# Transformer layer: attention over convolved keys, then routed expert feed-forward

A Trainium2 kernel in raw Bass for eight cores, and a series of changes to it. Each change is traced through the code, then its result is given.

For each of two batches of 2048 tokens, `a_stats`, `a_norm` and `a_transpose` normalise 128-row tiles and bring them through the two `xnb` buffers and PSUM into `xnT`, from which `conv` and `project` make queries, and keys and values at half length. `attention` walks 32 pairs P of query block and head pair, with 8 key chunks kc each: TensorE computes scores and sums, ScalarE the exponentials, VectorE the reciprocal into `rc` and the scaling, while the `side` functions slip router, loading and weight work between the steps. `ffn` then runs 19 tiles of 256 tokens through the weights of each tile's expert, with rows gathered and scattered by indirect DMA. Every instruction goes into one of five engine queues through `E.emit`; the order between instructions rests on semaphore counts captured at emission, with steps of 1 for compute instructions and 16 for DMAs.

## The inputs

The reference program's inputs, by name, type and shape, before any split over the cores:

~~~text
L0_attn_x: float32 [16, 2048, 1024]
L0_attn_q_w: float32 [1024, 1024]
L0_attn_q_b: float32 [1024]
L0_attn_k_w: float32 [1024, 1024]
L0_attn_k_b: float32 [1024]
L0_attn_v_w: float32 [1024, 1024]
L0_attn_v_b: float32 [1024]
L0_attn_conv_w: float32 [1024, 1, 3]
L0_attn_conv_b: float32 [1024]
L0_attn_out_w: float32 [1024, 1024]
L0_attn_out_b: float32 [1024]
L0_ffn_W_router: float32 [1024, 4]
L0_ffn_W1: float32 [4, 1024, 4096]
L0_ffn_b1: float32 [4, 4096]
L0_ffn_Wo: float32 [4096, 1024]
L0_ffn_bo: float32 [1024]
L0_ffn_ln_gamma: float32 [1024]
L0_ffn_ln_beta: float32 [1024]
~~~

## The kernel

This version passes the check below. Parts that the changes do not touch are left out, as marked.

~~~python
import numpy as np
import contextlib
import concourse.bass as bass
import concourse.mybir as mybir
from concourse.bass_utils import run_bass_kernel_spmd
F32 = mybir.dt.float32
BF16 = mybir.dt.bfloat16
I32 = mybir.dt.int32
U8 = mybir.dt.uint8
AF = mybir.ActivationFunctionType
ALU = mybir.AluOpType
AX = mybir.AxisListType
N_CORES = 8
D = 1024
CC = 8
NE = 4
NIS = 8
NH = 16
HP = NH // 2
LN1_EPS = 1e-5
LN2_EPS = 1e-12
ENGS = ("sync", "scalar", "vector", "tensor", "gpsimd")
class Sem:
    def __init__(self, handle, name):
        self.h = handle
        self.name = name
        self.n = 0
class Emitter:
    def __init__(self):
        self.ops = {e: [] for e in ENGS}
    def emit(self, eng, fn, waits=(), incs=()):
        ws = tuple((s, v) for (s, v) in waits if v and v > 0)
        for s, k in incs:
            s.n += k
        self.ops[eng].append((fn, ws, tuple(incs)))
    def run(self, eng_name, eng):
        for fn, waits, incs in self.ops[eng_name]:
            for s, v in waits:
                eng.wait_ge(s.h, v)
            instr = fn(eng) if fn is not None else None
            for s, k in incs:
                instr.then_inc(s.h, k)
def pack_inputs(inputs):
    f = np.ascontiguousarray
    d = {}
    def packT(w):
        return f(w.T.reshape(CC, 128, D).transpose(1, 0, 2).reshape(128, CC * D))
# ... lines 48 to 58 left out
    w1 = np.asarray(inputs["L0_ffn_W1"], np.float32)
    d["w1"] = f(w1.reshape(NE, CC, 128, NIS, 512).transpose(0, 3, 2, 1, 4)
                .reshape(NE * NIS, 128, CC * 512))
    b1 = np.asarray(inputs["L0_ffn_b1"], np.float32)
    d["b1"] = f(b1.reshape(NE, 32, 128).transpose(0, 2, 1).reshape(NE * 128, 32))
    wo = np.asarray(inputs["L0_ffn_Wo"], np.float32)
    d["wo"] = f(wo.reshape(NIS, 4, 128, D).transpose(0, 2, 1, 3).reshape(NIS, 128, 4 * D))
    d["rows"] = f(np.stack([
        np.asarray(inputs["L0_ffn_ln_gamma"], np.float32),
        np.asarray(inputs["L0_ffn_ln_beta"], np.float32),
        np.asarray(inputs["L0_attn_out_b"], np.float32),
        np.asarray(inputs["L0_ffn_bo"], np.float32),
        np.asarray(inputs["L0_attn_v_b"], np.float32),
    ], axis=0))
    d["eye"] = np.eye(128, dtype=np.float32)
    d["tri"] = f(np.triu(np.ones((128, 128), np.float32), 1))
    return d
class Tok:
    def __init__(self):
        self.bank = {i: [] for i in range(8)}
        self.store = []
def build_nc(seq=2048, nb=2, debug=False):
    NT = seq // 128
    KEYS = seq // 2
    NKC = KEYS // 128
    NQB = seq // 512
    NTOK = nb * seq
    TILE = 256
    NJ = (NTOK + NE * (TILE - 1)) // TILE
    NSL = NJ * (TILE // 128)
    NW1SLOT = 6
    NPAIR = NQB * HP
    nc = bass.Bass("TRN2", target_bir_lowering=False)
    def din(name, shape, dt=F32):
        return nc.dram_tensor(name, shape, dt, kind="ExternalInput").ap()
    def dint(name, shape, dt):
        return nc.dram_tensor(name, shape, dt, kind="Internal").ap()
    x_d = din("x", [NTOK, D])
    out_d = nc.dram_tensor("out", [NTOK, D], F32, kind="ExternalOutput").ap()
    qwT_d, kwT_d, vwT_d, owT_d = [din(n, [128, CC * D]) for n in ("qwT", "kwT", "vwT", "owT")]
    qb_d, kb_d = din("qb", [128, CC]), din("kb", [128, CC])
    convw_d, convb_d = din("convw", [128, CC * 3]), din("convb", [128, CC])
    wr_d = din("wr", [NE, D])
    w1_d = din("w1", [NE * NIS, 128, CC * 512])
    b1_d = din("b1", [NE * 128, 32])
    wo_d = din("wo", [NIS, 128, 4 * D])
    rows_d = din("rows", [5, D])
    tri_d, eye_d = din("tri", [128, 128]), din("eye", [128, 128])
    scrW1 = dint("scrW1", [NE * NIS * 128, CC * 512], BF16)
    xn_d = dint("xn_d", [NTOK + 128, D], F32)
    xnb_d = dint("xnb_d", [NTOK + 128, D], BF16)
    xa_d = dint("xa_d", [NTOK + 128, D], F32)
    st = contextlib.ExitStack()
    def sb(name, shape, dt):
        return st.enter_context(nc.sbuf_tensor(name, shape, dt))
    def mksem(name):
        return Sem(st.enter_context(nc.semaphore(name)), name)
    sCONST, sCAST, sROW, sRT, sRT2 = [mksem(n) for n in ("sCONST", "sCAST", "sROW", "sRT", "sRT2")]
    sWQ, sWK, sWV, sWO, sWR, sVB = [mksem(n) for n in ("sWQ", "sWK", "sWV", "sWO", "sWR", "sVB")]
    sX = [mksem(f"sX{i}") for i in range(4)]
    sXN = [mksem(f"sXN{i}") for i in range(4)]
    sXNB = [mksem(f"sXNB{i}") for i in range(2)]
    sSTL = [mksem(f"sSTL{i}") for i in range(3)]
    sSTS = [mksem(f"sSTS{i}") for i in range(3)]
    sW1 = [mksem(f"sW1_{i}") for i in range(6)]
    sWo = [mksem(f"sWo{i}") for i in range(NIS)]
    sB1 = [mksem(f"sB1_{i}") for i in range(2)]
    sXB = [mksem(f"sXB{i}") for i in range(3)]
    sXG = [mksem(f"sXG{i}") for i in range(2)]
    sXA = [mksem(f"sXA{i}") for i in range(2)]
    sYO = [mksem(f"sYO{i}") for i in range(2)]
    sT, sSC, sV, sG = mksem("sT"), mksem("sSC"), mksem("sV"), mksem("sG")
    own = {"tensor": sT, "scalar": sSC, "vector": sV, "gpsimd": sG}
    E = Emitter()
    K = Tok()
    def op(eng, fn, waits=(), inc=True):
        E.emit(eng, fn, waits=list(waits), incs=[(own[eng], 1)] if inc else [])
        return (own[eng], own[eng].n)
    def dma(eng, fn, sem, waits=()):
        E.emit(eng, fn, waits=list(waits), incs=[(sem, 16)])
        return (sem, sem.n)
# ... lines 140 to 158 left out
    def place(name, shape, dt, off):
        with contextlib.ExitStack() as c:
            if off:
                c.enter_context(nc.sbuf_tensor("pad_" + name, [128, off], U8))
            return c.enter_context(nc.sbuf_tensor(name, shape, dt))
    def bank(name, shape, dt, at):
        with contextlib.ExitStack() as c:
            if at:
                c.enter_context(nc.psum_tensor("pad_" + name, [128, at * 512], F32))
            return c.enter_context(nc.psum_tensor(name, shape, dt))
    KB = 1024
    O_QT, O_KT, O_V, O_OW, O_QW, O_VW, O_KW, O_ROWS = [k * KB for k in (0, 32, 48, 64, 80, 96, 112, 128)]
    O_XNT = 144 * KB
    O_XNB = O_XNT + 2 * 8320
    O_P = O_XNB + 4 * KB
    O_OTP = O_P + 8 * KB
    O_RC = O_OTP + 16 * KB
    O_STG = O_RC + 2 * KB
# ... lines 177 to 204 left out
    m_ones = op("vector", lambda v: v.memset(ones64[:, :], 1.0))
    def load_w(dst, src, sem, waits=()):
        return dma("gpsimd", lambda g: g.dma_start(dst[:, :], src[:, :]), sem, waits)
    W = {}
    ring = {"n": 0, "free": [[], [], [], []], "xnb": [[], []]}
    tile_in = {}
    xn_at, xnb_at, xnt_at = {}, {}, {}
    q_last, kv_last, conv_last = {}, {}, {}
    def a_load(gt):
        s_ = ring["n"] % 4
        ring["n"] += 1
        m = dma("sync", lambda s, s_=s_: s.dma_start(row[s_][:, :], x_d[gt * 128:(gt + 1) * 128, :]),
                sX[s_], ring["free"][s_])
        tile_in[gt] = [s_, m]
    def a_stats(gt):
        s_, m = tile_in[gt]
        for h in range(2):
            m2 = op("vector", lambda v, h_=h: v.bn_stats(
                lst[:, s_, 6 * h_:6 * h_ + 6], row[s_][:, h_ * 512:(h_ + 1) * 512]), [m])
        m = op("vector", lambda v: v.bn_aggr(lmv[:, s_, :], lst[:, s_, :]), [m2])
        m = op("vector", lambda v: v.tensor_scalar(
            lrs[:, s_, 0:1], lmv[:, s_, 1:2], LN1_EPS, None, op0=ALU.add), [m])
        m = op("gpsimd", lambda g: g.tensor_tensor(
            lrs[:, s_, 1:2], lrs[:, s_, 0:1], mhalf[:, 0:1], op=ALU.pow), [m])
        tile_in[gt].append(m)
    def a_norm(gt):
        s_, _, m = tile_in[gt]
        x2 = gt % 2
        m = op("vector", lambda v: v.tensor_scalar(
            lrs[:, s_, 2:3], lmv[:, s_, 0:1], lrs[:, s_, 1:2], -1.0, op0=ALU.mult, op1=ALU.mult), [m])
        m1 = op("scalar", lambda s: s.activation(
            row[s_][:, :], row[s_][:, :], AF.Identity, bias=lrs[:, s_, 2:3], scale=lrs[:, s_, 1:2]), [m])
        xn_at[gt] = dma("sync", lambda s: s.dma_start(xn_d[gt * 128:(gt + 1) * 128, :], row[s_][:, :]),
                        sXN[s_], [m1])
        m2 = op("scalar", lambda s: s.copy(xnb[x2][:, :], row[s_][:, :]), [m1] + ring["xnb"][x2])
        xnb_at[gt] = dma("sync", lambda s: s.dma_start(xnb_d[gt * 128:(gt + 1) * 128, :], xnb[x2][:, :]),
                         sXNB[x2], [m2])
        ring["free"][s_] = [xn_at[gt], m2]
        tile_in[gt].append(m2)
    def a_transpose(gt, at):
        b, t = divmod(gt, NT)
        blk, q = t // 4, t % 4
        x2, dst = gt % 2, xnT[(t // 4) % 2]
        gb = b * NQB + blk
        m2 = tile_in[gt][3]
        for cc in range(CC):
            m = op("tensor", lambda t_, c=cc: t_.transpose(
                ps_t[at][:, c, :], xnb[x2][:, c * 128:(c + 1) * 128], eye_bf[:, :]),
                ([m2, m_const] + K.bank[at]) if cc == 0 else [], inc=cc == CC - 1)
        ring["xnb"][x2] = [m, xnb_at[gt]]
        w = [m]
        if gb >= 2:
            w.append(q_last[gb - 2])
        me = op("vector", lambda v: v.tensor_copy(dst[:, :, 8 + q * 128:8 + (q + 1) * 128], ps_t[at][:, :, :]), w)
        K.bank[at] = [me]
        if q == 3:
            xnt_at[gb] = me
    qev, kev, vev = {}, {}, {}
    s_last, pv_last = {}, {}
    qr = [0]
    def acc_bank():
        r = qr[0] % 4
        qr[0] += 1
        return r
    xd_free = [[], []]
    conv_m = {}
    def conv(b, blk, cc):
        x = xnT[blk % 2]
        i = cc % 2
        gb = b * NQB + blk
        w = [xnt_at[gb], m_const]
        if cc == 0:
            if blk == 0:
                conv_m["edge", gb] = op("vector", lambda v: v.memset(x[:, :, 7:8], 0.0), w)
            else:
                conv_m["edge", gb] = op("vector", lambda v: v.tensor_copy(
                    x[:, :, 7:8], xnT[(blk - 1) % 2][:, :, 519:520]), w)
            w = w + xd_free[blk % 2] + ([pv_last[b - 1]] if b else [])
        w.append(conv_m["edge", gb])
        m = op("vector", lambda v: v.tensor_scalar(
            ctmp[2 * i][:, :], x[:, cc, 7:518:2], convw_sb[:, 3 * cc:3 * cc + 1], convb_sb[:, cc:cc + 1],
            op0=ALU.mult, op1=ALU.add), w)
        m = op("vector", lambda v: v.scalar_tensor_tensor(
            ctmp[2 * i + 1][:, :], x[:, cc, 8:519:2], convw_sb[:, 3 * cc + 1:3 * cc + 2], ctmp[2 * i][:, :],
            op0=ALU.mult, op1=ALU.add), [m])
        conv_m[gb] = op("vector", lambda v: v.scalar_tensor_tensor(
            xd[blk % 2][:, cc, :], x[:, cc, 9:520:2], convw_sb[:, 3 * cc + 2:3 * cc + 3], ctmp[2 * i + 1][:, :],
            op0=ALU.mult, op1=ALU.add), [m])
    def q_group(b, blk, oc):
        gb = b * NQB + blk
        r = acc_bank()
        for cc in range(CC):
            m = op("tensor", lambda t, c=cc: t.matmul(
                ps_q[r][:, :], qw[:, c * D + oc * 128:c * D + (oc + 1) * 128], xnT[blk % 2][:, c, 8:520],
                start=(c == 0), stop=(c == CC - 1)),
                ([W["q"], xnt_at[gb]] + K.bank[r]) if cc == 0 else [], inc=cc == CC - 1)
        q_last[gb] = m
        w = [m, m_const] + ([s_last[(b - 1, blk)]] if b else [])
        qev[(b, blk)] = op("scalar", lambda s: s.activation(
            qT[:, blk, oc, :], ps_q[r][:, :], AF.Identity, bias=qb_sb[:, oc:oc + 1]), w)
        K.bank[r] = [qev[(b, blk)]]
    def k_group(b, blk, oc):
        gb = b * NQB + blk
        r = acc_bank()
        for cc in range(CC):
            m = op("tensor", lambda t, c=cc: t.matmul(
                ps_q[r][:, 0:256], kw[:, c * D + oc * 128:c * D + (oc + 1) * 128], xd[blk % 2][:, c, :],
                start=(c == 0), stop=(c == CC - 1)),
                ([W["k"], conv_m[gb]] + K.bank[r]) if cc == 0 else [], inc=cc == CC - 1)
        kv_last["k", gb] = m
        w = [m, m_const] + ([s_last[(b - 1, NQB - 1)]] if b else [])
        kev[(b, blk)] = op("scalar", lambda s: s.activation(
            kT[:, oc, blk * 256:(blk + 1) * 256], ps_q[r][:, 0:256], AF.Identity, bias=kb_sb[:, oc:oc + 1]), w)
        K.bank[r] = [kev[(b, blk)]]
    def v_group(b, blk, kt, oh):
# ... lines 320 to 332 left out
        K.bank[r] = [vev[(b, blk)]]
    def project(b, order, todo):
        W["vb"] = dma("sync", lambda s: s.dma_start(vb_bc[:, :], rows_d[4:5, :].broadcast_to([128, D])), sVB,
                      [pv_last[b - 1]] if b else [])
        for kind, blk in order:
            for i in range(4 if kind == "v" else 8):
                for fn in todo.get((kind, blk, i), []):
                    fn()
                if kind == "q":
                    q_group(b, blk, i)
                elif kind == "k":
                    k_group(b, blk, i)
                else:
                    v_group(b, blk, i // 2, i % 2)
        for e in range(NE):
            W["wr"] = dma("sync", lambda s, e_=e: s.dma_start(
                wrb[:, e_, :], wr_d[e_:e_ + 1, :].broadcast_to([128, D])), sWR,
                [kv_last["k", b * NQB + NQB - 1]])
    def router(b):
        got = {}
        def fetch(t):
            s_ = ring["n"] % 4
            ring["n"] += 1
            gt = b * NT + t
            got[t] = (s_, dma("sync", lambda s: s.dma_start(row[s_][:, :], xn_d[gt * 128:(gt + 1) * 128, :]),
                              sX[s_], ring["free"][s_] + [xn_at[gt]]))
        for t in range(3):
            fetch(t)
        for t in range(NT):
            if t + 3 < NT:
                fetch(t + 3)
            s_, m = got[t]
            for e in range(NE):
                me = op("vector", lambda v, s_=s_, e_=e, t_=t: v.scalar_tensor_tensor(
                    dump[:, :], row[s_][:, :], 1.0, wrb[:, e_, :], op0=ALU.mult, op1=ALU.mult,
                    accum_out=lg[:, t_ * NE + e_:t_ * NE + e_ + 1]), [m, W["wr"], q_last[(b + 1) * NQB - 1], (sV, sV.n)])
                ring["free"][s_] = [me]
                yield True
        K.router = me
        for e in range(NE):
            dst = masks_all[:, b * NT * NE + e:(b + 1) * NT * NE:NE]
            first = True
            for j in range(NE):
                if j == e:
                    continue
                cmp_ = ALU.is_gt if j < e else ALU.is_ge
                to = dst if first else mtmp[:, :]
                m = op("vector", lambda v, to_=to, e_=e, j_=j, c_=cmp_: v.tensor_tensor(
                    to_, lg[:, e_:NT * NE:NE], lg[:, j_:NT * NE:NE], op=c_), [(sV, sV.n)])
                if not first:
                    m = op("vector", lambda v, d_=dst: v.tensor_tensor(d_, d_, mtmp[:, :], op=ALU.mult), [m])
                first = False
            yield True
        K.masks = m
    cast = {"n": 0}
    stn = [0]
    stg_free = [[], [], []]
    out_x = {}
    otp_at, op_last = {}, {}
    def load_out_x(gt):
        s_ = stn[0] % 3
        stn[0] += 1
        out_x[gt] = (s_, dma("sync", lambda s: s.dma_start(stg[s_][:, :], x_d[gt * 128:(gt + 1) * 128, :]),
                             sSTL[s_], stg_free[s_]))
    def out_unit(b, qb, u, si):
        tt, oh = divmod(u, 2)
        gt = b * NT + qb * 4 + tt
        for oc in range(CC):
            m = op("tensor", lambda t, o=oc: t.matmul(
                ps_a[si][:, :], otp[qb % 2][:, o, tt * 128:(tt + 1) * 128],
                ow[:, o * D + oh * 512:o * D + (oh + 1) * 512], start=(o == 0), stop=(o == CC - 1)),
                ([otp_at[(b, qb)], W["o"]] + K.bank[4 + 2 * si]) if oc == 0 else [], inc=oc == CC - 1)
        op_last[(b, qb)] = m
        s_, mx = out_x[gt]
        m = op("vector", lambda v: v.tensor_tensor(
            stg[s_][:, oh * 512:(oh + 1) * 512], ps_a[si][:, :], stg[s_][:, oh * 512:(oh + 1) * 512], op=ALU.add),
            [m, mx])
        K.bank[4 + 2 * si] = [m]
        if oh == 1:
            K.store.append((b, gt, s_, m))
    def flush_stores():
        for b, gt, s_, m in K.store:
            stg_free[s_] = [dma("sync", lambda s, g_=gt, s_=s_: s.dma_start(
                xa_d[g_ * 128:(g_ + 1) * 128, :], stg[s_][:, :]), sSTS[s_], [m])]
            if gt + 3 < (b + 1) * NT:
                load_out_x(gt + 3)
        K.store = []
    def attention(b, side):
        NG = NPAIR * NKC
# ... lines 422 to 424 left out
        def scores(g):
            P, kc = divmod(g, NKC)
            qb, hp = divmod(P, HP)
            w = [e_at[g - 2]] if g >= 2 else K.bank[2 * (g % 2)] + K.bank[2 * (g % 2) + 1]
            if hp == 0 and kc == 0:
                w = w + [qev[(b, qb)]]
            if g < NKC:
                w = w + [kev[(b, kc // 2)]]
            for h in range(2):
                m = op("tensor", lambda t, h_=h: t.matmul(
                    ps_s[g % 2][:, h_ * 512:(h_ + 1) * 512],
                    kT[64 * h_:64 * (h_ + 1), hp, kc * 128:(kc + 1) * 128],
                    qT[64 * h_:64 * (h_ + 1), qb, hp, :], start=True, stop=True), w if h == 0 else [], inc=h == 1)
            s_at[g] = m
            s_last[(b, qb)] = m
        def expo(g):
            w = [s_at[g]]
            if g >= 4:
                w.append(pv_at[g - 4])
            elif g == 0:
                w = w + [vev[(b, NQB - 1)], conv_m[b * NQB + NQB - 1]]
            e_at[g] = op("scalar", lambda s: s.activation(
                pbuf[g % 4][:, :], ps_s[g % 2][:, :], AF.Exp, scale=0.125), w)
        def values(g):
            P, kc = divmod(g, NKC)
            qb, hp = divmod(P, HP)
            si = P % 2
            w = [e_at[g]]
            if kc == 0:
                w = w + K.bank[4 + 2 * si] + K.bank[5 + 2 * si]
            if g < NKC:
                w = w + [vev[(b, kc // 2)], m_ones]
            for h in range(2):
                op("tensor", lambda t, h_=h: t.matmul(
                    ps_a[si][64 * h_:64 * (h_ + 1), :], v_sb[:, kc, (2 * hp + h_) * 64:(2 * hp + h_ + 1) * 64],
                    pbuf[g % 4][:, h_ * 512:(h_ + 1) * 512], start=(kc == 0), stop=(kc == NKC - 1)),
                    w if h == 0 else [], inc=False)
            for h in range(2):
                m = op("tensor", lambda t, h_=h: t.matmul(
                    ps_m[si][64 * h_:64 * (h_ + 1), :], ones64[:, :],
                    pbuf[g % 4][:, h_ * 512:(h_ + 1) * 512], start=(kc == 0), stop=(kc == NKC - 1)),
                    inc=h == 1)
            pv_at[g] = m
            pv_last[b] = m
            if kc == NKC - 1:
                m = op("vector", lambda v: v.reciprocal(rc[:, :], ps_m[si][:, :]), [m])
                K.bank[5 + 2 * si] = [m]
                w = [m]
                if qb >= 2:
                    w.append(op_last[(b, qb - 2)])
                elif b:
                    w = w + [op_last[(b - 1, NQB - 2 + qb)], kv_last["v", b * NQB + NQB - 1]]
                else:
                    w.append(kv_last["v", b * NQB + NQB - 1])
                m = op("vector", lambda v: v.tensor_tensor(
                    otp[qb % 2][:, hp, :], ps_a[si][:, :], rc[:, :], op=ALU.mult), w)
                K.bank[4 + 2 * si] = [m]
                otp_at[(b, qb)] = m
        scores(0)
        scores(1)
        for g in range(NG):
            P, kc = divmod(g, NKC)
            qb, hp = divmod(P, HP)
            if kc == 0 and cast["n"] < NE * NIS and (P % 4 < 3 if b == 0 else P % 2 == 0):
                cast["n"] += 1
                dma("gpsimd", lambda g_, p_=cast["n"] - 1: g_.dma_start(
                    scrW1[p_ * 128:(p_ + 1) * 128, :], w1_d[p_, :, :]), sCAST, [(sT, sT.n)])
            expo(g)
            if g + 2 < NG:
                scores(g + 2)
            if kc == 5 and qb >= 1:
                out_unit(b, qb - 1, hp, (P + 1) % 2)
            if kc == 1:
                flush_stores()
            side(P, kc)
            values(g)
        for i in range(4):
            K.bank[i] = [e_at[NG - 1]]
    def out_tail(b):
        def unit(u):
            out_unit(b, NQB - 1, u, u % 2)
            if u % 2 == 0 or u == 7:
                flush_stores()
        return [lambda u_=u: unit(u_) for u in range(2 * 4)]
    def route():
        NTT = nb * NT
        NM = NTT * NE
        at = [O_XNT]
        def rsb(name, shape, dt=F32):
            t = place("rt_" + name, shape, dt, at[0])
            at[0] += (shape[1] * 4 + 31) // 32 * 32
            return t
# ... lines 517 to 534 left out
        def dve(fn, waits=()):
            return op("vector", fn, list(waits) + [(sV, sV.n)])
        m0 = q_last[nb * NQB - 1]
        m_tri = dma("sync", lambda s: s.dma_start(tri[:, :], tri_d[:, :]), sRT, [m0, (sV, sV.n)])
# ... lines 539 to 571 left out
        SH = TILE.bit_length() - 1
# ... lines 573 to 606 left out
        def over(ap, n, m):
            return ap.rearrange("p (t o) -> p t o", o=1).broadcast_to([128, n, m])
        def under(ap, n, m):
            return ap.rearrange("p (o t) -> p o t", o=1).broadcast_to([128, n, m])
        yield "slot"
        H = NTT // 2
# ... lines 613 to 650 left out
    def row_bc(i):
        return rows_d[i:i + 1, :].broadcast_to([128, D])
    M = {}
    def ffn_rows():
        free = [t for f in stg_free for t in f]
        for dst, i in ((gam, 0), (bet, 1), (bo, 3)):
            M["rows"] = dma("sync", lambda s, d_=dst, i_=i: s.dma_start(d_[:, :], row_bc(i_)), sROW, free)
        M["rows"] = dma("sync", lambda s: s.dma_start(xa[:, 0, :], row_bc(2)), sROW, [pv_last[nb - 1]])
        M["bet"] = op("vector", lambda v: v.tensor_tensor(bet[:, :], bet[:, :], xa[:, 0, :], op=ALU.add), [M["rows"]])
# ... lines 660 to 665 left out
    def by_expert(s, table, base, rows, step):
        q = s.alloc_register()
        s.reg_mul(q, ereg[0], step)
        s.reg_add(q, q, base)
        at = s.snap(q, donate=True, min_val=base, max_val=(NE - 1) * step + base)
        view = table[0:rows, :]
        return q, bass.AP(tensor=view.tensor, offset=at, ap=view.ap)
    def dyn_load(s, dst, table, base, step):
        q, src = by_expert(s, table, base, 128, step)
        d = s.dma_start(dst, src)
        s.free_register(q)
        return d
    def read_expert(s, j):
        if 0 not in ereg:
            ereg[0] = s.alloc_register("tile_expert")
        return s.reg_load(ereg[0], texp[0:1, j:j + 1])
    def load_w1(k):
        j, i = divmod(k, NIS)
        sl = k % NW1SLOT
        if i == 0:
            E.emit("sync", lambda s, j_=j: read_expert(s, j_), waits=[K.texp] if j == 0 else [])
            E.emit("sync", lambda s, j_=j: dyn_load(
                s, b1t[:, j_ % 2, :].bitcast(U8), b1_d.bitcast(U8), 0, 128 * 128),
                waits=[gel[(j - 2, NIS - 1, 1)]] if j >= 2 else [], incs=[(sB1[j % 2], 16)])
            b1_ld[j] = (sB1[j % 2], sB1[j % 2].n)
        E.emit("sync", lambda s, i_=i, sl_=sl: dyn_load(
            s, w1[:, sl_, :].bitcast(U8), scrW1.bitcast(U8), i_ * 128 * CC * 1024, NIS * 128 * CC * 1024),
            waits=[u_done[divmod(k - NW1SLOT, NIS)]] if k >= NW1SLOT else [
                (sCAST, sCAST.n), (q_last[nb * NQB - 1], kv_last["v", nb * NQB - 1], K.router)[k // 2]],
            incs=[(sW1[sl], 16)])
        w1_ld[k] = (sW1[sl], sW1[sl].n)
    def gather_x(j):
        for a in range(2):
            E.emit("gpsimd", lambda g, j_=j, a_=a: g.indirect_dma_start(
                xr[:, j_ % 2, a_, :], None, xn_d[:, :],
                bass.IndirectOffsetOnAxis(perm[:, 2 * j_ + a_:2 * j_ + a_ + 1], 0)),
                waits=[xr_free[(j - 2, a)]] if j >= 2 else [op_last[(nb - 1, NQB - 1)]], incs=[(sXG[j % 2], 16)])
        xr_ld[j] = (sXG[j % 2], sXG[j % 2].n)
    def gather_a(j, a):
        w = [xa_free[(j - 1, a)]] if j >= 1 else [M["bet"]] + [(q, q.n) for q in sSTS]
        E.emit("gpsimd", lambda g, j_=j, a_=a: g.indirect_dma_start(
            xa[:, a_, :], None, xa_d[:, :],
            bass.IndirectOffsetOnAxis(perm[:, 2 * j_ + a_:2 * j_ + a_ + 1], 0)),
            waits=w, incs=[(sXA[a], 16)])
        xa_ld[(j, a)] = (sXA[a], sXA[a].n)
    def gather_b(j):
        for a in range(2):
            E.emit("gpsimd", lambda g, j_=j, a_=a: g.indirect_dma_start(
                xb[:, j_ % 3, a_, :], None, xnb_d[:, :],
                bass.IndirectOffsetOnAxis(perm[:, 2 * j_ + a_:2 * j_ + a_ + 1], 0)),
                waits=[t_done[(j - 3, a)]] if j >= 3 else [K.perm, K.pads] + [(q, q.n) for q in sXNB + sXN], incs=[(sXB[j % 3], 16)])
        xb_ld[j] = (sXB[j % 3], sXB[j % 3].n)
    def transpose_x(j, a):
        w = [xb_ld[j]]
        w = w + K.bank[3]
        for cc in range(CC):
            E.emit("tensor", lambda t, j_=j, a_=a, c=cc: t.transpose(
                ptr[:, c, :], xb[:, j_ % 3, a_, c * 128:(c + 1) * 128], eye_bf[:, :]),
                waits=w if cc == 0 else [], incs=[(sT, 1)] if cc == CC - 1 else [])
        t_done[(j, a)] = (sT, sT.n)
        w = [t_done[(j, a)]]
        if j >= 2:
            w.append(u_done[(j - 2, NIS - 1)])
        E.emit("vector", lambda v, j_=j, a_=a: v.tensor_copy(
            xg[:, j_ % 2, :, a_ * 128:(a_ + 1) * 128], ptr[:, :, :]), waits=w, incs=[(sV, 1)])
        tev[(j, a)] = (sV, sV.n)
        K.bank[3] = [tev[(j, a)]]
    def up(j, i):
        k = j * NIS + i
        for h in range(2):
# ... lines 736 to 739 left out
            for q in range(2):
                ic = 2 * h + q
                for cc in range(CC):
                    E.emit("tensor", lambda t, r_=r, q_=q, ic_=ic, c=cc, j_=j, sl=k % NW1SLOT: t.matmul(
                        pu[r_][:, q_, :], w1[:, sl, c * 512 + ic_ * 128:c * 512 + (ic_ + 1) * 128],
                        xg[:, j_ % 2, c, :], start=(c == 0), stop=(c == CC - 1)),
                        waits=w if (q == 0 and cc == 0) else [],
                        incs=[(sT, 1)] if (q == 1 and cc == CC - 1) else [])
            m = (sT, sT.n)
# ... lines 749 to 764 left out
    def down(j, i):
        k = j * NIS + i
        for a in range(2):
            for oh in range(2):
                for ic in range(4):
# ... lines 770 to 776 left out
                    E.emit("tensor", lambda t, a_=a, o=oh, ic_=ic, i_=i, k_=k: t.matmul(
                        py[:, 2 * a_ + o, :], it[:, k_ % 3, ic_, a_ * 128:(a_ + 1) * 128],
                        wo[:, i_, ic_ * D + o * 512:ic_ * D + (o + 1) * 512],
                        start=(i_ == 0 and ic_ == 0), stop=(i_ == NIS - 1 and ic_ == 3)),
                        waits=w, incs=[(sT, 1)] if (a == 1 and oh == 1 and ic == 3) else [])
        d_done[(j, i)] = (sT, sT.n)
    def finish(j):
        p = j % 2
        def v1(fn, waits=()):
            E.emit("vector", fn, waits=waits, incs=[(sV, 1)])
            return (sV, sV.n)
        for a in range(2):
# ... lines 789 to 795 left out
        for a in range(2):
# ... lines 797 to 803 left out
            m = v1(lambda v, a_=a: v.bn_aggr(mv[:, a_, :], bst[:, a_, :]), [(sV, sV.n)])
            m = v1(lambda v, a_=a: v.tensor_scalar(rsd[:, a_:a_ + 1], mv[:, a_, 1:2], LN2_EPS, None, op0=ALU.add), [m])
            E.emit("gpsimd", lambda g, a_=a: g.tensor_tensor(
                rsd[:, 2 + a_:3 + a_], rsd[:, a_:a_ + 1], mhalf[:, a_:a_ + 1], op=ALU.pow),
                waits=[m], incs=[(sG, 1)])
            rs[a] = (sG, sG.n)
        for a in range(2):
# ... lines 811 to 813 left out
            m = v1(lambda v, y_=y: v.tensor_tensor(y_, y_, gam[:, :], op=ALU.mult), [m])
            m = v1(lambda v, y_=y: v.tensor_tensor(y_, y_, bet[:, :], op=ALU.add), [m])
            m = v1(lambda v, y_=y, a_=a: v.tensor_tensor(y_, y_, xa[:, a_, :], op=ALU.add), [m, xa_ld[(j, a)]])
            xa_free[(j, a)] = m
            E.emit("gpsimd", lambda g, y_=y, j_=j, a_=a: g.indirect_dma_start(
                out_d[:, :], bass.IndirectOffsetOnAxis(perm[:, 2 * j_ + a_:2 * j_ + a_ + 1], 0), y_, None,
                bounds_check=NTOK - 1, oob_is_err=False), waits=[m], incs=[(sYO[p], 16)])
            sc_out[(j, a)] = sYO[p].n
            if j + 1 < NJ:
                gather_a(j + 1, a)
        if j + 2 < NJ:
            gather_x(j + 2)
    sc_out = {}
    def load_wo(i):
        w = s_last[(nb - 1, 2 if i < 3 else 3)] if i < 6 else pv_last[nb - 1]
        wo_ld[i] = dma("gpsimd", lambda g: g.dma_start(wo[:, i, :], wo_d[i, :, :]), sWo[i], [w])
    def ffn(tail):
        for a in range(2):
            transpose_x(0, a)
        for j in range(NJ):
            for i in range(NIS):
                up(j, i)
                if j == 0 and i < 3:
                    for fn in tail[3 * i:3 * i + 3]:
                        fn()
                    if i == 2:
                        ffn_rows()
                        for i_ in range(3, NIS):
                            load_wo(i_)
                        gather_b(3)
                        for j_ in range(2):
                            gather_x(j_)
                            gather_a(0, j_)
                if i == 0 and j >= 1:
                    down(j - 1, NIS - 1)
                    finish(j - 1)
                elif i == 2 and j == 0:
                    down(0, 0)
                    down(0, 1)
                elif i >= 2 or i >= 1 and j >= 1:
                    down(j, i - 1)
                if i in (4, 6) and j + 1 < NJ:
                    transpose_x(j + 1, (i - 4) // 2)
                if i == 6 and j + 4 < NJ:
                    gather_b(j + 4)
        down(NJ - 1, NIS - 1)
        finish(NJ - 1)
    def later(todo, at, fn):
        todo.setdefault(at, []).append(fn)
    for t in range(4):
        a_load(t)
    W["q"] = load_w(qw, qwT_d, sWQ)
    for t in range(6):
        a_stats(t)
        a_norm(t)
        if t < 4:
            a_transpose(t, (5, 7)[t % 2])
            a_load(t + 4)
    W["k"] = load_w(kw, kwT_d, sWK, [W["q"]])
    todo = {}
    for t in range(2):
        later(todo, ("q", 0, t), lambda t_=t: a_stats(6 + t_))
    for blk, tr, nrm in ((1, (("q", 0, 1), ("q", 0, 3), ("q", 0, 5), ("q", 0, 7)), None),
                         (2, (("k", 1, 0), ("k", 1, 3), ("k", 1, 6), ("v", 1, 1)), (("k", 0, 2), ("k", 0, 4))),
                         (3, (("k", 2, 1), ("k", 2, 4), ("k", 2, 7), ("v", 2, 1)), (("q", 2, 2), ("q", 2, 5)))):
        for t in range(2):
            if nrm:
                later(todo, nrm[t], lambda g_=4 * blk + t: a_norm(g_))
        for t in range(4):
            later(todo, tr[t], lambda g_=4 * blk + t, t_=t: a_transpose(g_, (5, 7)[t_ % 2]))
            if t < 2:
                later(todo, tr[t], lambda g_=4 * blk + t + 2: a_norm(g_))
    for t in range(4):
        later(todo, ("q", 1, t), lambda t_=t: a_load(8 + t_))
        later(todo, ("q", 1, 4 + t), lambda t_=t: a_stats(8 + t_))
        later(todo, ("k", 1, (1, 2, 4, 6)[t]), lambda t_=t: a_load(12 + t_))
        later(todo, (("q", 2, 0), ("q", 2, 3), ("q", 2, 6), ("k", 2, 0))[t], lambda t_=t: a_stats(12 + t_))
    for c in range(CC):
        for blk, at in ((0, ("q", 0, c)), (1, ("k", 0, c)), (2, ("q", 2, c)), (3, ("q", 3, c))):
            later(todo, at, lambda b_=blk, c_=c: conv(0, b_, c_))
    def next_w(name, dst, src, sem, after):
        W[name] = load_w(dst, src, sem, [W[after]])
    later(todo, ("q", 1, 0), lambda: next_w("v", vw, vwT_d, sWV, "k"))
    later(todo, ("k", 1, 0), lambda: next_w("o", ow, owT_d, sWO, "v"))
    project(0, [("q", 0), ("q", 1), ("k", 0), ("v", 0), ("k", 1), ("v", 1),
                ("q", 2), ("k", 2), ("v", 2), ("q", 3), ("k", 3), ("v", 3)], todo)
    r0 = router(0)
    def side0(P, kc):
        if kc in (2, 3, 6) and "k1" not in M and not next(r0, False):
            M["k1"] = W["k"] = load_w(kw, kwT_d, sWK, [K.router])
            for t in range(4):
                a_load(NT + t)
        if P >= NPAIR - 4:
            gt = NT + P - (NPAIR - 4)
            if kc == 1:
                a_stats(gt)
            elif kc == 4:
                a_norm(gt)
            elif kc == 6:
                a_transpose(gt, 5 + 2 * ((P + 1) % 2))
                a_load(gt + 4)
    attention(0, side0)
    todo = {}
    for blk in range(NQB):
        groups = [("q", blk, g) for g in range(8)] + [("k", blk, g) for g in range(8)] + [("v", blk, g) for g in range(4)]
        for c in range(CC):
            later(todo, groups[c], lambda b_=blk, c_=c: conv(1, b_, c_))
        for t in range(4):
            gt = NT + 4 * (blk + 1) + t
            if blk < NQB - 1:
                later(todo, groups[(2, 6, 9, 11)[t]], lambda g_=gt: a_stats(g_))
                later(todo, groups[(6, 9, 13, 15)[t]], lambda g_=gt: a_norm(g_))
                later(todo, groups[(8, 12, 16, 18)[t]], lambda g_=gt, t_=t: a_transpose(g_, (5, 7)[t_ % 2]))
            if blk < NQB - 2:
                later(todo, groups[(8, 12, 16, 18)[t]], lambda g_=gt: a_load(g_ + 4))
    for u, fn in enumerate(out_tail(0)):
        later(todo, ("q", 0, u + 1) if u < 7 else ("k", 0, 0), fn)
    project(1, [(k, blk) for blk in range(NQB) for k in "qkv"], todo)
    r1, rt = router(1), route()
    def side1(P, kc):
        K.at = 5 + 2 * ((P + 1) % 2)
        if P == 0 and kc == 2:
            next(rt)
        elif kc in (2, 3, 6) and "r1" not in M:
            if not next(r1, False):
                M["r1"] = True
        elif "r1" in M and "rt" not in M and (kc == 6 or "rs" in M and kc in (2, 3, 4)):
            M["rs"] = True
            step = next(rt)
            if step == "perm":
                M["rt"] = True
                for j in range(3):
                    gather_b(j)
                for i in range(3):
                    if P >= 3 * HP:
                        load_wo(i)
        elif "rt" in M and "w1" not in M and P >= 3 * HP:
            M["w1"] = True
            for k in range(NW1SLOT):
                load_w1(k)
    attention(1, side1)
    for i in range(3):
        if i not in wo_ld:
            load_wo(i)
    ffn(out_tail(1))
    E.emit("sync", None, waits=[(sYO[0], sYO[0].n), (sYO[1], sYO[1].n)])
    with nc.Block() as blk:
        blk.sync(lambda e: E.run("sync", e))
        blk.scalar(lambda e: E.run("scalar", e))
        blk.vector(lambda e: E.run("vector", e))
        blk.tensor(lambda e: E.run("tensor", e))
        blk.gpsimd(lambda e: E.run("gpsimd", e))
    st.close()
    nc.finalize()
# ... lines 968 to 986 left out
~~~

## The check

Each version is built for the chip and then run in the instruction-level simulator with its race detector on. The run must end, and the outputs must be finite and agree with the reference within bounds. A version can fail by a data race (a PSUM bank conflict among them), a semaphore race, a deadlock, NaN or inf, wrong values, a read of memory that it has not written, or a refusal by the build. The simulator fills memory that was never written with NaN and refuses most reads of bytes that still belong to an earlier tile.

## Change 1, to the kernel above

~~~diff
--- before.py
+++ after.py
@@ -257,8 +257,16 @@
             w.append(q_last[gb - 2])
         me = op("vector", lambda v: v.tensor_copy(dst[:, :, 8 + q * 128:8 + (q + 1) * 128], ps_t[at][:, :, :]), w)
         K.bank[at] = [me]
+        if q == 0 and blk == 0:
+            op("vector", lambda v: v.memset(dst[:, :, 7:8], 0.0), w)
         if q == 3:
             xnt_at[gb] = me
+            if blk < NQB - 1:
+                w = [me]
+                if gb >= 1:
+                    w.append(q_last[gb - 1])
+                op("vector", lambda v: v.tensor_copy(
+                    xnT[(blk + 1) % 2][:, :, 7:8], dst[:, :, 519:520]), w)
     qev, kev, vev = {}, {}, {}
     s_last, pv_last = {}, {}
     qr = [0]
@@ -274,13 +282,7 @@
         gb = b * NQB + blk
         w = [xnt_at[gb], m_const]
         if cc == 0:
-            if blk == 0:
-                conv_m["edge", gb] = op("vector", lambda v: v.memset(x[:, :, 7:8], 0.0), w)
-            else:
-                conv_m["edge", gb] = op("vector", lambda v: v.tensor_copy(
-                    x[:, :, 7:8], xnT[(blk - 1) % 2][:, :, 519:520]), w)
             w = w + xd_free[blk % 2] + ([pv_last[b - 1]] if b else [])
-        w.append(conv_m["edge", gb])
         m = op("vector", lambda v: v.tensor_scalar(
             ctmp[2 * i][:, :], x[:, cc, 7:518:2], convw_sb[:, 3 * cc:3 * cc + 1], convb_sb[:, cc:cc + 1],
             op0=ALU.mult, op1=ALU.add), w)
@@ -863,7 +865,7 @@
     for t in range(4):
         a_load(t)
     W["q"] = load_w(qw, qwT_d, sWQ)
-    for t in range(6):
+    for t in range(8):
         a_stats(t)
         a_norm(t)
         if t < 4:
@@ -871,23 +873,18 @@
             a_load(t + 4)
     W["k"] = load_w(kw, kwT_d, sWK, [W["q"]])
     todo = {}
-    for t in range(2):
-        later(todo, ("q", 0, t), lambda t_=t: a_stats(6 + t_))
-    for blk, tr, nrm in ((1, (("q", 0, 1), ("q", 0, 3), ("q", 0, 5), ("q", 0, 7)), None),
-                         (2, (("k", 1, 0), ("k", 1, 3), ("k", 1, 6), ("v", 1, 1)), (("k", 0, 2), ("k", 0, 4))),
-                         (3, (("k", 2, 1), ("k", 2, 4), ("k", 2, 7), ("v", 2, 1)), (("q", 2, 2), ("q", 2, 5)))):
-        for t in range(2):
-            if nrm:
-                later(todo, nrm[t], lambda g_=4 * blk + t: a_norm(g_))
-        for t in range(4):
-            later(todo, tr[t], lambda g_=4 * blk + t, t_=t: a_transpose(g_, (5, 7)[t_ % 2]))
-            if t < 2:
-                later(todo, tr[t], lambda g_=4 * blk + t + 2: a_norm(g_))
     for t in range(4):
+        later(todo, ("q", 0, 2 * t + 1), lambda t_=t: a_transpose(4 + t_, (5, 7)[t_ % 2]))
         later(todo, ("q", 1, t), lambda t_=t: a_load(8 + t_))
         later(todo, ("q", 1, 4 + t), lambda t_=t: a_stats(8 + t_))
-        later(todo, ("k", 1, (1, 2, 4, 6)[t]), lambda t_=t: a_load(12 + t_))
-        later(todo, (("q", 2, 0), ("q", 2, 3), ("q", 2, 6), ("k", 2, 0))[t], lambda t_=t: a_stats(12 + t_))
+        later(todo, ("k", 0, 2 * t), lambda t_=t: a_norm(8 + t_))
+        later(todo, (("k", 1, 0), ("k", 1, 3), ("k", 1, 6), ("v", 1, 1))[t],
+              lambda t_=t: a_transpose(8 + t_, (5, 7)[t_ % 2]))
+        later(todo, ("k", 1, 2 * t), lambda t_=t: a_load(12 + t_))
+        later(todo, ("q", 2, 2 * t), lambda t_=t: a_stats(12 + t_))
+        later(todo, ("q", 2, 2 * t + 1), lambda t_=t: a_norm(12 + t_))
+        later(todo, (("k", 2, 1), ("k", 2, 4), ("k", 2, 7), ("v", 2, 1))[t],
+              lambda t_=t: a_transpose(12 + t_, (5, 7)[t_ % 2]))
     for c in range(CC):
         for blk, at in ((0, ("q", 0, c)), (1, ("k", 0, c)), (2, ("q", 2, c)), (3, ("q", 3, c))):
             later(todo, at, lambda b_=blk, c_=c: conv(0, b_, c_))
~~~

The change moves the writes of column 7 of xnT from conv into a_transpose and reorders the first batch's loads, statistics, norms and transposes. Two things are to be checked: whether each xnb buffer is transposed before a_norm writes a later tile into it, and whether column 7 of each xnT buffer keeps its block's value until that block's last conv has read it.

`a_norm(gt)` fills `xnb[gt % 2]` under `ring["xnb"][x2]`, which `a_transpose` sets to `[m, xnb_at[gt]]`. The opening loop now runs t = 0 to 7 but transposes only while `t < 4`. After `a_transpose(2)` the entry of buffer 0 holds that transpose and `xnb_at[2]`, a count of 32 on `sXNB[0]`. `a_norm(4)` refills the buffer under it, and tile 4's store to `xnb_d` will raise the count to 48.

`a_norm(6)` then writes `xnb[0]` under the same entry, still 32. Neither tile 4's store nor `a_transpose(4)`, emitted only at `("q", 0, 1)`, is waited for. The copy may overwrite the bytes that the store is reading: a data race, after which tile 4's transpose may read tile 6.

Column 7 breaks as well. At `("q", 0, 7)`, `a_transpose(7)` precedes `conv(0, 0, 7)` and replaces column 7 of `xnT[0]`, which that conv still needs as zero. This is met later, because `a_transpose(7)` waits for tile 7's `s.copy`, behind tile 6's on ScalarE's in-order queue.

Verdict: it fails with a data race.

Result: the version failed with a data race.

~~~text
RaceCondition: Single-core race (core 0)
WRITE(xnb0) without proper synchronization with prior op READ(xnb0) that updates sXNB0 to 48, but this WRITE only waited on sXNB0 >= 32. The prior op is SDMA packets on HWDGE queue of SP (qSPDynamicHW) engines 0,1,2,3,4,5,6,7,8,9,10,11,12,13,14,15 (#17 on engine 0).
Prior Instruction I-81 :  SP DMACopy out=[dt.bfloat16@xnb_d_set+524288:[[1024, 128], [1, 1024]]] in=[dt.bfloat16@xnb0_set:[[1024, 128], [1, 1024]]] queue=qSPDynamicHW mode=Copy oob_is_err=True cce_op=AluOpType.bypass single_packet=False ant_dge_precooked=True  update:S[sXNB0]+=16
Current Instruction I-1449 : ACT TensorCopy out=[dt.bfloat16@xnb0_set:[[1024, 128], [1, 1024]]] in=[dt.float32@row2_set:[[1024, 128], [1, 1024]]]  update:S[sSC]++1
~~~

## Change 2, to the kernel above

~~~diff
--- before.py
+++ after.py
@@ -104,6 +104,7 @@
     wo_d = din("wo", [NIS, 128, 4 * D])
     rows_d = din("rows", [5, D])
     tri_d, eye_d = din("tri", [128, 128]), din("eye", [128, 128])
+    scrWo = dint("scrWo", [NIS * 128, 4 * D], BF16)
     scrW1 = dint("scrW1", [NE * NIS * 128, CC * 512], BF16)
     xn_d = dint("xn_d", [NTOK + 128, D], F32)
     xnb_d = dint("xnb_d", [NTOK + 128, D], BF16)
@@ -385,6 +386,16 @@
             yield True
         K.masks = m
     cast = {"n": 0}
+    def cast_piece():
+        p = cast["n"]
+        cast["n"] += 1
+        if p < NE * NIS:
+            dma("gpsimd", lambda g: g.dma_start(
+                scrW1[p * 128:(p + 1) * 128, :], w1_d[p, :, :]), sCAST, [(sT, sT.n)])
+        elif p < NE * NIS + NIS:
+            i = p - NE * NIS
+            dma("gpsimd", lambda g: g.dma_start(
+                scrWo[i * 128:(i + 1) * 128, :], wo_d[i, :, :]), sCAST, [(sT, sT.n)])
     stn = [0]
     stg_free = [[], [], []]
     out_x = {}
@@ -485,10 +496,8 @@
         for g in range(NG):
             P, kc = divmod(g, NKC)
             qb, hp = divmod(P, HP)
-            if kc == 0 and cast["n"] < NE * NIS and (P % 4 < 3 if b == 0 else P % 2 == 0):
-                cast["n"] += 1
-                dma("gpsimd", lambda g_, p_=cast["n"] - 1: g_.dma_start(
-                    scrW1[p_ * 128:(p_ + 1) * 128, :], w1_d[p_, :, :]), sCAST, [(sT, sT.n)])
+            if kc == 0 and (P >= 2 and P % 2 == 0 if b == 0 else P % 4 < 3):
+                cast_piece()
             expo(g)
             if g + 2 < NG:
                 scores(g + 2)
@@ -826,7 +835,8 @@
     sc_out = {}
     def load_wo(i):
         w = s_last[(nb - 1, 2 if i < 3 else 3)] if i < 6 else pv_last[nb - 1]
-        wo_ld[i] = dma("gpsimd", lambda g: g.dma_start(wo[:, i, :], wo_d[i, :, :]), sWo[i], [w])
+        wo_ld[i] = dma("gpsimd", lambda g: g.dma_start(wo[:, i, :], scrWo[i * 128:(i + 1) * 128, :]), sWo[i],
+                       [w, (sCAST, sCAST.n)])
     def ffn(tail):
         for a in range(2):
             transpose_x(0, a)
@@ -863,12 +873,18 @@
     for t in range(4):
         a_load(t)
     W["q"] = load_w(qw, qwT_d, sWQ)
+    for t in range(4):
+        a_stats(t)
     for t in range(6):
-        a_stats(t)
+        if t >= 2:
+            a_transpose(t - 2, (5, 7)[t % 2])
+        if t >= 4:
+            a_stats(t)
         a_norm(t)
         if t < 4:
-            a_transpose(t, (5, 7)[t % 2])
             a_load(t + 4)
+    for t in range(2, 4):
+        a_transpose(t, (5, 7)[t % 2])
     W["k"] = load_w(kw, kwT_d, sWK, [W["q"]])
     todo = {}
     for t in range(2):
@@ -899,19 +915,20 @@
                 ("q", 2), ("k", 2), ("v", 2), ("q", 3), ("k", 3), ("v", 3)], todo)
     r0 = router(0)
     def side0(P, kc):
-        if kc in (2, 3, 6) and "k1" not in M and not next(r0, False):
+        if P >= 3 and kc in (2, 3, 6) and "k1" not in M and not next(r0, False):
             M["k1"] = W["k"] = load_w(kw, kwT_d, sWK, [K.router])
             for t in range(4):
                 a_load(NT + t)
-        if P >= NPAIR - 4:
-            gt = NT + P - (NPAIR - 4)
-            if kc == 1:
-                a_stats(gt)
-            elif kc == 4:
-                a_norm(gt)
-            elif kc == 6:
-                a_transpose(gt, 5 + 2 * ((P + 1) % 2))
-                a_load(gt + 4)
+        gt = NT + P - (NPAIR - 5)
+        if kc == 4 and P >= NPAIR - 5 and P < NPAIR - 1:
+            a_stats(gt)
+        elif kc == 4 and P == NPAIR - 1:
+            a_norm(gt - 1)
+        if kc == 3 and P >= NPAIR - 4 and P < NPAIR - 1:
+            a_norm(gt - 1)
+        elif kc == 6 and P >= NPAIR - 4:
+            a_transpose(gt - 1, 5 + 2 * ((P + 1) % 2))
+            a_load(gt + 3)
     attention(0, side0)
     todo = {}
     for blk in range(NQB):
@@ -926,15 +943,17 @@
                 later(todo, groups[(8, 12, 16, 18)[t]], lambda g_=gt, t_=t: a_transpose(g_, (5, 7)[t_ % 2]))
             if blk < NQB - 2:
                 later(todo, groups[(8, 12, 16, 18)[t]], lambda g_=gt: a_load(g_ + 4))
+    for blk, kind in ((0, "k"), (0, "v"), (1, "q"), (1, "k"), (2, "q"), (2, "k"), (3, "q")):
+        later(todo, (kind, blk, 2), cast_piece)
     for u, fn in enumerate(out_tail(0)):
         later(todo, ("q", 0, u + 1) if u < 7 else ("k", 0, 0), fn)
     project(1, [(k, blk) for blk in range(NQB) for k in "qkv"], todo)
     r1, rt = router(1), route()
     def side1(P, kc):
         K.at = 5 + 2 * ((P + 1) % 2)
-        if P == 0 and kc == 2:
+        if P == 1 and kc == 2:
             next(rt)
-        elif kc in (2, 3, 6) and "r1" not in M:
+        elif P >= 2 and kc in (2, 3, 6) and "r1" not in M:
             if not next(r1, False):
                 M["r1"] = True
         elif "r1" in M and "rt" not in M and (kc == 6 or "rs" in M and kc in (2, 3, 4)):
~~~

The change stages wo through scrWo with cast_piece, spreads the casts differently, starts both routers later, and reorders the statistics, norms and transposes of the opening and of side0. Two things are to be checked: whether every piece of scrWo is written before load_wo reads it, and whether xnb holds the tile that each a_transpose names when that transpose reads it.

`attention(0)` calls `cast_piece` at even P from 2 to 30, 15 times, and `project(1)` 7 times. `scrW1` takes 32 pieces and `scrWo` 8, so 18 remain; with `P % 4 < 3` in `attention(1)` the fortieth piece is issued at P = 22. `side1` calls `load_wo` only from `P >= 3 * HP`, which is 24, with a wait for sCAST at 640. The first place holds.

In the opening loop `a_transpose(2)` runs at t = 4, just before `a_norm(4)` refills `xnb[0]`. That refill waits on `ring["xnb"][0]`: this transpose and `xnb_at[2]`. The added `for t in range(2, 4):` then transposes tile 2 again out of `xnb[0]`, waiting on `tile_in[2][3]`, `m_const` and `K.bank[5]`, which are tile 2's copy, the constants and the evacuation of tile 2's first transpose. Tile 4's copy and this second read do not wait for each other: a data race on `xnb[0]`.

The `P >= 3` guard also leaves pair 1's reciprocal into `rc` without a wait on pair 0's multiply. That lies in `attention(0)`, long after the opening loop.

Verdict: it fails with a data race.

Result: the version failed with a data race.

~~~text
RaceCondition: Single-core race (core 0)
WRITE(xnb0) without proper synchronization with prior op READ(xnb0) which is PE instruction #33, but this WRITE is only synchronized with PE instructions through #24.
Prior Instruction I-8301 :  PE Matmult out=[dt.bfloat16@ps_t5_set:[[1024, 128], [1, 128]]] in=[dt.bfloat16@eye_bf_set:[[128, 128], [1, 128]], dt.bfloat16@xnb0_set:[[1024, 128], [1, 128]]] start_tensor_calc=True stop_tensor_calc=True is_transpose=True tile_size=(128, 128) tile_position=(0, 0) 
Current Instruction I-1437 : ACT TensorCopy out=[dt.bfloat16@xnb0_set:[[1024, 128], [1, 1024]]] in=[dt.float32@row0_set:[[1024, 128], [1, 1024]]]  update:S[sSC]++1
~~~

## Change 3, to the kernel above

~~~diff
--- before.py
+++ after.py
@@ -274,13 +274,7 @@
         gb = b * NQB + blk
         w = [xnt_at[gb], m_const]
         if cc == 0:
-            if blk == 0:
-                conv_m["edge", gb] = op("vector", lambda v: v.memset(x[:, :, 7:8], 0.0), w)
-            else:
-                conv_m["edge", gb] = op("vector", lambda v: v.tensor_copy(
-                    x[:, :, 7:8], xnT[(blk - 1) % 2][:, :, 519:520]), w)
             w = w + xd_free[blk % 2] + ([pv_last[b - 1]] if b else [])
-        w.append(conv_m["edge", gb])
         m = op("vector", lambda v: v.tensor_scalar(
             ctmp[2 * i][:, :], x[:, cc, 7:518:2], convw_sb[:, 3 * cc:3 * cc + 1], convb_sb[:, cc:cc + 1],
             op0=ALU.mult, op1=ALU.add), w)
~~~

The change removes from conv the memset and the tensor_copy that write column 7 of xnT, together with the wait on conv_m["edge", gb]. Two things are to be checked: whether column 7 of xnT holds the left neighbour that the first tap needs in every block, and whether the waits that remain order each conv after the writes of the xnT columns it reads.

`a_transpose` writes `dst[:, :, 8 + q * 128:8 + (q + 1) * 128]` for q = 0 to 3, columns 8 to 519 of an `xnT` buffer. The first tap of `conv` reads `x[:, cc, 7:518:2]`, the 256 columns 7, 9, and so on to 517. Column 7 was the target of the two deleted instructions: zero for `blk == 0`, column 519 of the other buffer otherwise.

The first reader is `conv(0, 0, 0)`, queued at `("q", 0, 0)` on `xnT[0]`. Of the 256 elements of its first tap in each partition, 255 come from the transposes, and the one in column 7 has had no write. Blocks 1 to 3 would likewise lack their left neighbour.

The remaining waits of `conv(0, 0, 0)` are `xnt_at[gb]` and `m_const`. `xnt_at[0]` is the sV count of the evacuation for q = 3, and VectorE's queue is in order with one increment per evacuation, so columns 8 to 519 are ordered before the read. That place holds, but a wait cannot supply a column without a writer: the first tap reads memory that was not written.

Verdict: it reads memory that it has not written, or goes out of bounds.

Result: the version read memory that it had not written, or went out of bounds.

~~~text
RuntimeError: Attempt to read data for sbuf tensor xnT0 (id: 49) accessed memory that's partially uninitialized
~~~

## Change 4, to the kernel above

This one passes the check and is taken as given; later changes start from it.

~~~diff
--- before.py
+++ after.py
@@ -77,6 +77,7 @@
     def __init__(self):
         self.bank = {i: [] for i in range(8)}
         self.store = []
+        self.rc = []
 def build_nc(seq=2048, nb=2, debug=False):
     NT = seq // 128
     KEYS = seq // 2
@@ -104,6 +105,7 @@
     wo_d = din("wo", [NIS, 128, 4 * D])
     rows_d = din("rows", [5, D])
     tri_d, eye_d = din("tri", [128, 128]), din("eye", [128, 128])
+    scrWo = dint("scrWo", [NIS * 128, 4 * D], BF16)
     scrW1 = dint("scrW1", [NE * NIS * 128, CC * 512], BF16)
     xn_d = dint("xn_d", [NTOK + 128, D], F32)
     xnb_d = dint("xnb_d", [NTOK + 128, D], BF16)
@@ -385,6 +387,16 @@
             yield True
         K.masks = m
     cast = {"n": 0}
+    def cast_piece():
+        p = cast["n"]
+        cast["n"] += 1
+        if p < NE * NIS:
+            dma("gpsimd", lambda g: g.dma_start(
+                scrW1[p * 128:(p + 1) * 128, :], w1_d[p, :, :]), sCAST, [(sT, sT.n)])
+        elif p < NE * NIS + NIS:
+            i = p - NE * NIS
+            dma("gpsimd", lambda g: g.dma_start(
+                scrWo[i * 128:(i + 1) * 128, :], wo_d[i, :, :]), sCAST, [(sT, sT.n)])
     stn = [0]
     stg_free = [[], [], []]
     out_x = {}
@@ -467,7 +479,7 @@
             pv_at[g] = m
             pv_last[b] = m
             if kc == NKC - 1:
-                m = op("vector", lambda v: v.reciprocal(rc[:, :], ps_m[si][:, :]), [m])
+                m = op("vector", lambda v: v.reciprocal(rc[:, :], ps_m[si][:, :]), [m] + K.rc)
                 K.bank[5 + 2 * si] = [m]
                 w = [m]
                 if qb >= 2:
@@ -480,15 +492,14 @@
                     otp[qb % 2][:, hp, :], ps_a[si][:, :], rc[:, :], op=ALU.mult), w)
                 K.bank[4 + 2 * si] = [m]
                 otp_at[(b, qb)] = m
+                K.rc = [m]
         scores(0)
         scores(1)
         for g in range(NG):
             P, kc = divmod(g, NKC)
             qb, hp = divmod(P, HP)
-            if kc == 0 and cast["n"] < NE * NIS and (P % 4 < 3 if b == 0 else P % 2 == 0):
-                cast["n"] += 1
-                dma("gpsimd", lambda g_, p_=cast["n"] - 1: g_.dma_start(
-                    scrW1[p_ * 128:(p_ + 1) * 128, :], w1_d[p_, :, :]), sCAST, [(sT, sT.n)])
+            if kc == 0 and (P >= 2 and P % 2 == 0 if b == 0 else P % 4 < 3):
+                cast_piece()
             expo(g)
             if g + 2 < NG:
                 scores(g + 2)
@@ -826,7 +837,8 @@
     sc_out = {}
     def load_wo(i):
         w = s_last[(nb - 1, 2 if i < 3 else 3)] if i < 6 else pv_last[nb - 1]
-        wo_ld[i] = dma("gpsimd", lambda g: g.dma_start(wo[:, i, :], wo_d[i, :, :]), sWo[i], [w])
+        wo_ld[i] = dma("gpsimd", lambda g: g.dma_start(wo[:, i, :], scrWo[i * 128:(i + 1) * 128, :]), sWo[i],
+                       [w, (sCAST, sCAST.n)])
     def ffn(tail):
         for a in range(2):
             transpose_x(0, a)
@@ -863,11 +875,15 @@
     for t in range(4):
         a_load(t)
     W["q"] = load_w(qw, qwT_d, sWQ)
+    for t in range(4):
+        a_stats(t)
     for t in range(6):
-        a_stats(t)
+        if t >= 2:
+            a_transpose(t - 2, (5, 7)[t % 2])
+        if t >= 4:
+            a_stats(t)
         a_norm(t)
         if t < 4:
-            a_transpose(t, (5, 7)[t % 2])
             a_load(t + 4)
     W["k"] = load_w(kw, kwT_d, sWK, [W["q"]])
     todo = {}
@@ -899,7 +915,7 @@
                 ("q", 2), ("k", 2), ("v", 2), ("q", 3), ("k", 3), ("v", 3)], todo)
     r0 = router(0)
     def side0(P, kc):
-        if kc in (2, 3, 6) and "k1" not in M and not next(r0, False):
+        if P >= 3 and kc in (2, 3, 6) and "k1" not in M and not next(r0, False):
             M["k1"] = W["k"] = load_w(kw, kwT_d, sWK, [K.router])
             for t in range(4):
                 a_load(NT + t)
@@ -926,15 +942,17 @@
                 later(todo, groups[(8, 12, 16, 18)[t]], lambda g_=gt, t_=t: a_transpose(g_, (5, 7)[t_ % 2]))
             if blk < NQB - 2:
                 later(todo, groups[(8, 12, 16, 18)[t]], lambda g_=gt: a_load(g_ + 4))
+    for blk, kind in ((0, "k"), (0, "v"), (1, "q"), (1, "k"), (2, "q"), (2, "k"), (3, "q")):
+        later(todo, (kind, blk, 2), cast_piece)
     for u, fn in enumerate(out_tail(0)):
         later(todo, ("q", 0, u + 1) if u < 7 else ("k", 0, 0), fn)
     project(1, [(k, blk) for blk in range(NQB) for k in "qkv"], todo)
     r1, rt = router(1), route()
     def side1(P, kc):
         K.at = 5 + 2 * ((P + 1) % 2)
-        if P == 0 and kc == 2:
+        if P == 1 and kc == 2:
             next(rt)
-        elif kc in (2, 3, 6) and "r1" not in M:
+        elif P >= 2 and kc in (2, 3, 6) and "r1" not in M:
             if not next(r1, False):
                 M["r1"] = True
         elif "r1" in M and "rt" not in M and (kc == 6 or "rs" in M and kc in (2, 3, 4)):
~~~

## Change 5, on top of change 4

~~~diff
--- before.py
+++ after.py
@@ -837,8 +837,7 @@
     sc_out = {}
     def load_wo(i):
         w = s_last[(nb - 1, 2 if i < 3 else 3)] if i < 6 else pv_last[nb - 1]
-        wo_ld[i] = dma("gpsimd", lambda g: g.dma_start(wo[:, i, :], scrWo[i * 128:(i + 1) * 128, :]), sWo[i],
-                       [w, (sCAST, sCAST.n)])
+        wo_ld[i] = dma("gpsimd", lambda g: g.dma_start(wo[:, i, :], wo_d[i, :, :]), sWo[i], [w])
     def ffn(tail):
         for a in range(2):
             transpose_x(0, a)
@@ -875,15 +874,11 @@
     for t in range(4):
         a_load(t)
     W["q"] = load_w(qw, qwT_d, sWQ)
-    for t in range(4):
+    for t in range(6):
         a_stats(t)
-    for t in range(6):
-        if t >= 2:
-            a_transpose(t - 2, (5, 7)[t % 2])
-        if t >= 4:
-            a_stats(t)
         a_norm(t)
         if t < 4:
+            a_transpose(t, (5, 7)[t % 2])
             a_load(t + 4)
     W["k"] = load_w(kw, kwT_d, sWK, [W["q"]])
     todo = {}
@@ -919,15 +914,16 @@
             M["k1"] = W["k"] = load_w(kw, kwT_d, sWK, [K.router])
             for t in range(4):
                 a_load(NT + t)
-        if P >= NPAIR - 4:
-            gt = NT + P - (NPAIR - 4)
-            if kc == 1:
-                a_stats(gt)
-            elif kc == 4:
-                a_norm(gt)
-            elif kc == 6:
-                a_transpose(gt, 5 + 2 * ((P + 1) % 2))
-                a_load(gt + 4)
+        gt = NT + P - (NPAIR - 5)
+        if kc == 4 and P >= NPAIR - 5 and P < NPAIR - 1:
+            a_stats(gt)
+        elif kc == 4 and P == NPAIR - 1:
+            a_norm(gt - 1)
+        if kc == 3 and P >= NPAIR - 4 and P < NPAIR - 1:
+            a_norm(gt - 1)
+        elif kc == 6 and P >= NPAIR - 4:
+            a_transpose(gt - 1, 5 + 2 * ((P + 1) % 2))
+            a_load(gt + 3)
     attention(0, side0)
     todo = {}
     for blk in range(NQB):
~~~

The change makes load_wo read wo_d again, restores the earlier opening loop, and spreads the statistics, norms and transposes of side0 over five values of P. Two things are to be checked: whether router(0) has finished and a_load(NT) been issued before a_stats runs at P = NPAIR - 5, and whether each a_transpose in side0 reads xnb after its tile's a_norm and before the next overwrite.

`router(0)` yields 64 + 4 = 68 times, so the 69th call ends it; three calls per pair from P = 3 place that at P = 25, kc = 6, which issues `a_load` for tiles 16 to 19. In the new code `gt = NT + P - (NPAIR - 5)`, so `a_stats(16)` comes at P = 27, kc = 4, and waits on that load. Pairs without router steps keep `rc` ordered through `[m] + K.rc`.

At P = 28 side0 emits `a_norm(16)` at kc = 3, `a_stats(17)` at kc = 4, `a_transpose(16)` and `a_load(20)` at kc = 6. P = 29 and 30 do the same one tile on; P = 31 has `a_norm(19)` at kc = 4 and `a_transpose(19)` at kc = 6. Each transpose waits on `tile_in[gt][3]`, its own tile's copy. `a_norm(18)` refills `xnb[0]` at P = 30 under the entry set by `a_transpose(16)`; `a_norm(19)` follows `a_transpose(17)` likewise.

In the opening, tiles 4 and 5 are transposed at `("q", 0, 1)` and `("q", 0, 3)`, before `a_norm(6)` and `a_norm(7)`. `load_wo` reads the input `wo_d`, so it needs no wait on sCAST.

Verdict: it passes the check.

Result: the version passed the check.
